# One-hot table selection through row-relative ids computed on ScalarE, with eight selected tables, and a reinterleaved schedule with split high/low matmul passes in the MLP

A Trainium2 kernel in raw Bass, reviewed for correctness before it was run.

## The reference

~~~python
import numpy as np
import jax
import jax.numpy as jnp
def _softmax(x, axis=-1):
    return jax.nn.softmax(x, axis=axis)
def _gelu(x):
    return jax.nn.gelu(x, approximate=True)
def _silu(x):
    return jax.nn.silu(x)
def _sigmoid(x):
    return jax.nn.sigmoid(x)
def _layernorm(x, axis=-1, eps=1e-05):
    m = jnp.mean(x, axis=axis, keepdims=True)
    v = jnp.var(x, axis=axis, keepdims=True)
    return (x - m) / jnp.sqrt(v + eps)
def _scatter_add(tgt, idx, src, axis=0):
    return tgt.at[idx].add(src)
def _segment_sum(src, seg, n):
    return jax.ops.segment_sum(src, seg, n)
kernel_name = 'mk_dlrm_tower_d1_rec_r8_e5555d'
def setup_inputs(seed: int=0):
    np.random.seed(seed)
    _w = jnp.asarray
    def _rec_inputs():
        import jax
        import jax.numpy as jnp
        _tk = jax.random.key(seed)
        ids = jnp.stack([jax.random.randint(jax.random.fold_in(_tk, 200 + f), (512,), 0, v, jnp.int32) for f, v in enumerate([1250, 12500, 125000, 1000, 1250, 12500, 1250, 12500, 1000, 1000, 12500, 1000, 12500, 1000, 1250, 1250, 1250, 12500, 1000, 1250, 12500, 1250, 1250, 1250, 12500, 1250])], axis=1)
        tbl_0 = 0.05 * jax.random.normal(jax.random.fold_in(_tk, 500 + 0), (1250, 128), jnp.float32)
        tbl_1 = 0.05 * jax.random.normal(jax.random.fold_in(_tk, 500 + 1), (12500, 128), jnp.float32)
        tbl_2 = 0.05 * jax.random.normal(jax.random.fold_in(_tk, 500 + 2), (125000, 128), jnp.float32)
        tbl_3 = 0.05 * jax.random.normal(jax.random.fold_in(_tk, 500 + 3), (1000, 128), jnp.float32)
        tbl_4 = 0.05 * jax.random.normal(jax.random.fold_in(_tk, 500 + 4), (1250, 128), jnp.float32)
        tbl_5 = 0.05 * jax.random.normal(jax.random.fold_in(_tk, 500 + 5), (12500, 128), jnp.float32)
        tbl_6 = 0.05 * jax.random.normal(jax.random.fold_in(_tk, 500 + 6), (1250, 128), jnp.float32)
        tbl_7 = 0.05 * jax.random.normal(jax.random.fold_in(_tk, 500 + 7), (12500, 128), jnp.float32)
        tbl_8 = 0.05 * jax.random.normal(jax.random.fold_in(_tk, 500 + 8), (1000, 128), jnp.float32)
        tbl_9 = 0.05 * jax.random.normal(jax.random.fold_in(_tk, 500 + 9), (1000, 128), jnp.float32)
        tbl_10 = 0.05 * jax.random.normal(jax.random.fold_in(_tk, 500 + 10), (12500, 128), jnp.float32)
        tbl_11 = 0.05 * jax.random.normal(jax.random.fold_in(_tk, 500 + 11), (1000, 128), jnp.float32)
        tbl_12 = 0.05 * jax.random.normal(jax.random.fold_in(_tk, 500 + 12), (12500, 128), jnp.float32)
        tbl_13 = 0.05 * jax.random.normal(jax.random.fold_in(_tk, 500 + 13), (1000, 128), jnp.float32)
        tbl_14 = 0.05 * jax.random.normal(jax.random.fold_in(_tk, 500 + 14), (1250, 128), jnp.float32)
        tbl_15 = 0.05 * jax.random.normal(jax.random.fold_in(_tk, 500 + 15), (1250, 128), jnp.float32)
        tbl_16 = 0.05 * jax.random.normal(jax.random.fold_in(_tk, 500 + 16), (1250, 128), jnp.float32)
        tbl_17 = 0.05 * jax.random.normal(jax.random.fold_in(_tk, 500 + 17), (12500, 128), jnp.float32)
        tbl_18 = 0.05 * jax.random.normal(jax.random.fold_in(_tk, 500 + 18), (1000, 128), jnp.float32)
        tbl_19 = 0.05 * jax.random.normal(jax.random.fold_in(_tk, 500 + 19), (1250, 128), jnp.float32)
        tbl_20 = 0.05 * jax.random.normal(jax.random.fold_in(_tk, 500 + 20), (12500, 128), jnp.float32)
        tbl_21 = 0.05 * jax.random.normal(jax.random.fold_in(_tk, 500 + 21), (1250, 128), jnp.float32)
        tbl_22 = 0.05 * jax.random.normal(jax.random.fold_in(_tk, 500 + 22), (1250, 128), jnp.float32)
        tbl_23 = 0.05 * jax.random.normal(jax.random.fold_in(_tk, 500 + 23), (1250, 128), jnp.float32)
        tbl_24 = 0.05 * jax.random.normal(jax.random.fold_in(_tk, 500 + 24), (12500, 128), jnp.float32)
        tbl_25 = 0.05 * jax.random.normal(jax.random.fold_in(_tk, 500 + 25), (1250, 128), jnp.float32)
        _rk = jax.random.fold_in(_tk, 7)
        r_dense = -0.000520686 + 1.00062 * jax.random.normal(jax.random.fold_in(_rk, 101), (512, 128), jnp.float32)
        W_top1 = 0.0456912 * jax.random.normal(jax.random.fold_in(_tk, 801), (479, 512), jnp.float32)
        W_top2 = 0.0441942 * jax.random.normal(jax.random.fold_in(_tk, 802), (512, 256), jnp.float32)
        W_top3 = 0.0625 * jax.random.normal(jax.random.fold_in(_tk, 803), (256, 1), jnp.float32)
        b_top1 = jnp.zeros((512,), jnp.float32)
        b_top2 = jnp.zeros((256,), jnp.float32)
        return (r_dense, ids, tbl_0, tbl_1, tbl_2, tbl_3, tbl_4, tbl_5, tbl_6, tbl_7, tbl_8, tbl_9, tbl_10, tbl_11, tbl_12, tbl_13, tbl_14, tbl_15, tbl_16, tbl_17, tbl_18, tbl_19, tbl_20, tbl_21, tbl_22, tbl_23, tbl_24, tbl_25, W_top1, b_top1, W_top2, b_top2, W_top3)
    r_dense, ids, tbl_0, tbl_1, tbl_2, tbl_3, tbl_4, tbl_5, tbl_6, tbl_7, tbl_8, tbl_9, tbl_10, tbl_11, tbl_12, tbl_13, tbl_14, tbl_15, tbl_16, tbl_17, tbl_18, tbl_19, tbl_20, tbl_21, tbl_22, tbl_23, tbl_24, tbl_25, W_top1, b_top1, W_top2, b_top2, W_top3 = _rec_inputs()
    def _L0_rec_setup():
        import jax, jax.numpy as jnp
        import numpy as np
        B, NUM_EMBS, D = (2048, 26, 128)
        key = jax.random.key(seed)
        k1, k2 = jax.random.split(key)
        dense = jax.random.normal(k1, (B, D), dtype=jnp.float32)
        embs = jax.random.normal(k2, (B, NUM_EMBS, D), dtype=jnp.float32)
        return {'dense': dense, 'embs': embs}
    _L0_rec_all = _L0_rec_setup()
    _L0_rec_in = {k: v for k, v in _L0_rec_all.items() if k in ()}
    del _L0_rec_all
    return {'r_dense': r_dense, 'ids': ids, 'tbl_0': tbl_0, 'tbl_1': tbl_1, 'tbl_2': tbl_2, 'tbl_3': tbl_3, 'tbl_4': tbl_4, 'tbl_5': tbl_5, 'tbl_6': tbl_6, 'tbl_7': tbl_7, 'tbl_8': tbl_8, 'tbl_9': tbl_9, 'tbl_10': tbl_10, 'tbl_11': tbl_11, 'tbl_12': tbl_12, 'tbl_13': tbl_13, 'tbl_14': tbl_14, 'tbl_15': tbl_15, 'tbl_16': tbl_16, 'tbl_17': tbl_17, 'tbl_18': tbl_18, 'tbl_19': tbl_19, 'tbl_20': tbl_20, 'tbl_21': tbl_21, 'tbl_22': tbl_22, 'tbl_23': tbl_23, 'tbl_24': tbl_24, 'tbl_25': tbl_25, 'W_top1': W_top1, 'b_top1': b_top1, 'W_top2': W_top2, 'b_top2': b_top2, 'W_top3': W_top3}
def reference(r_dense, ids, tbl_0, tbl_1, tbl_2, tbl_3, tbl_4, tbl_5, tbl_6, tbl_7, tbl_8, tbl_9, tbl_10, tbl_11, tbl_12, tbl_13, tbl_14, tbl_15, tbl_16, tbl_17, tbl_18, tbl_19, tbl_20, tbl_21, tbl_22, tbl_23, tbl_24, tbl_25, W_top1, b_top1, W_top2, b_top2, W_top3):
    import jax
    import jax.numpy as jnp
    def _L0_rec_ref(dense, embs):
        import jax, jax.numpy as jnp
        import numpy as np
        B, NUM_EMBS, D = (2048, 26, 128)
        T = jnp.concatenate([dense[:, None, :], embs], axis=1)
        N = T.shape[1]
        Z = jnp.einsum('bnd,bmd->bnm', T, T)
        iu0, iu1 = jnp.triu_indices(N, k=1)
        return Z[:, iu0, iu1]
    e = jnp.stack([tbl_0[ids[:, 0]], tbl_1[ids[:, 1]], tbl_2[ids[:, 2]], tbl_3[ids[:, 3]], tbl_4[ids[:, 4]], tbl_5[ids[:, 5]], tbl_6[ids[:, 6]], tbl_7[ids[:, 7]], tbl_8[ids[:, 8]], tbl_9[ids[:, 9]], tbl_10[ids[:, 10]], tbl_11[ids[:, 11]], tbl_12[ids[:, 12]], tbl_13[ids[:, 13]], tbl_14[ids[:, 14]], tbl_15[ids[:, 15]], tbl_16[ids[:, 16]], tbl_17[ids[:, 17]], tbl_18[ids[:, 18]], tbl_19[ids[:, 19]], tbl_20[ids[:, 20]], tbl_21[ids[:, 21]], tbl_22[ids[:, 22]], tbl_23[ids[:, 23]], tbl_24[ids[:, 24]], tbl_25[ids[:, 25]]], axis=1)
    z = _L0_rec_ref(r_dense, e)
    z = z.reshape(z.shape[0], -1)
    h = jnp.concatenate([z, r_dense], axis=1)
    h = jnp.maximum(h @ W_top1 + b_top1, 0.0)
    h = jnp.maximum(h @ W_top2 + b_top2, 0.0)
    y = h @ W_top3
    return y
_drawn_inputs = setup_inputs
def setup_inputs(seed=0):
    import zlib
    import numpy as np
    out = dict(_drawn_inputs(seed))
    spreads = {'b_top1': (0.0, 0.1), 'b_top2': (0.0, 0.1)}
    factors = {}
    for name, (base, spread) in spreads.items():
        noise = np.random.default_rng([zlib.crc32(name.encode()), seed]).standard_normal(out[name].shape)
        drawn = base * np.exp(spread * noise) if base else spread * noise
        out[name] = jnp.asarray(drawn.astype(out[name].dtype))
    for name, factor in factors.items():
        out[name] = (out[name] * factor).astype(out[name].dtype)
    return out
~~~

## The kernel before

This version passed the check below.

~~~python
import numpy as np
import concourse.bass as bass
from concourse import mybir
from contextlib import ExitStack
P = 128
B = 512
D = 128
TILES = B // P
ROWS = [1250, 12500, 125000, 1000, 1250, 12500, 1250, 12500, 1000, 1000, 12500, 1000, 12500,
        1000, 1250, 1250, 1250, 12500, 1000, 1250, 12500, 1250, 1250, 1250, 12500, 1250]
TABLES = len(ROWS)
FEATURES = TABLES + 1
HIDDEN1, HIDDEN2 = 512, 256
N1 = HIDDEN1 // P
SELECT_PARTS = 125
SELECTED_COUNT = 10
SELECTED = sorted((f for f in range(TABLES) if ROWS[f] <= 1250), key=lambda f: ROWS[f])[:SELECTED_COUNT]
GATHERED = [f for f in range(TABLES) if f not in SELECTED]
PLACES = [ROWS[f] // SELECT_PARTS for f in SELECTED]
MAX_PLACES = max(PLACES)
CHUNK0 = [sum(PLACES[:k]) for k in range(SELECTED_COUNT + 1)]
ROW_NO_AT = {n: sum(m for m in sorted(set(PLACES)) if m < n) for n in sorted(set(PLACES))}
GROUP = 4
GROUPS = -(-len(GATHERED) // GROUP)
SLOTS = 32
SLOT_FEATURE = [f + 1 for f in GATHERED] + [f + 1 for f in SELECTED] + [0]
DENSE_SLOT = FEATURES - 1
SELECT_SLOT0 = len(GATHERED)
MOVING = FEATURES - 1
FOUR = P // SLOTS
PRODUCT_COLS = FOUR * MOVING
PRODUCTS_PER_BANK = 4
BATCH_BANKS = 2
BATCH_PRODUCTS = BATCH_BANKS * PRODUCTS_PER_BANK
BATCHES = P // (BATCH_PRODUCTS * FOUR)
HALF = SLOTS // 2
WIDE = MOVING - HALF + 1
NARROW = HALF - 1
TAIL_COLUMNS = HALF - WIDE
BIAS_AT = WIDE * SLOTS
PACKED = 3 * P
assert BIAS_AT < PACKED and TAIL_COLUMNS * (TAIL_COLUMNS + 1) // 2 <= HALF
def packed_at(j):
    if j >= HALF:
        return SLOTS * (j - HALF)
    if j > TAIL_COLUMNS:
        w = HALF - j
        return SLOTS * w + HALF + w
    return HALF + j * (j - 1) // 2
PAIR_CHUNKS = PACKED // P
DENSE_CHUNK = PAIR_CHUNKS
CHUNKS1 = PAIR_CHUNKS + 1
ONEHOTS = 8
IDS_BUFFERS = 3
RAW_BUFFERS = 2
WEIGHT_LOADS = 3
WEIGHT_COLS = CHUNKS1 * HIDDEN1 // 2
LOADS = SELECTED_COUNT + WEIGHT_LOADS
def raw_landed_at(n):
    return sum(32 if m < SELECTED_COUNT else 16 for m in range(n % RAW_BUFFERS, n + 1, RAW_BUFFERS))
def schedule():
    g = 0
    for k in range(SELECTED_COUNT):
        yield "select", k
        if k == 1:
            yield "dense_in", 0
        while g * SELECTED_COUNT < 2 * GROUPS * (k + 1) and g < 2 * GROUPS:
            yield "rows", g
            g += 1
    def products(t, batches=range(BATCHES)):
        for n in batches:
            yield "products", BATCHES * t + n
    def rows(t, groups):
        for n in groups:
            yield "rows", GROUPS * t + n
    late = range(GROUPS // 2, GROUPS)
    early = range(GROUPS // 2)
    yield from products(0)
    yield "weights_in", 0
    yield "weights_in", 1
    yield "pack", 0
    yield from products(1, (0, 1))
    yield "dense", 0
    yield "pairsT", 0
    yield "layer1", 0
    yield "weights_in", 2
    yield from products(1, (2, 3))
    yield "pack", 1
    yield "hiddenT", 0
    yield from rows(2, early)
    yield "layer2", 0
    yield "dense", 1
    yield "pairsT", 1
    yield "layer1", 1
    yield from rows(2, late)
    yield "hiddenT", 1
    yield "layer2", 1
    yield from products(2)
    yield "pack", 2
    yield "dense", 2
    yield from rows(3, early)
    yield "pairsT", 2
    yield "layer1", 2
    yield "hiddenT", 2
    yield "layer2", 2
    yield from rows(3, late)
    yield from products(3)
    yield "pack", 3
    yield "dense", 3
    yield "pairsT", 3
    yield "layer1", 3
    yield "hiddenT", 3
    yield "layer2", 3
SCHEDULE = list(schedule())
def build(nc, idx, ids_by_table, dense_t, tables, w1, w2, b2, w3, out):
    fp32, fp32r, i32 = mybir.dt.float32, mybir.dt.float32r, mybir.dt.int32
    ALU, ACT = mybir.AluOpType, mybir.ActivationFunctionType
    with ExitStack() as ctx:
        def sb(name, shape, dt=fp32):
            return ctx.enter_context(nc.sbuf_tensor(name, shape, dt))
        def sem(name):
            return ctx.enter_context(nc.semaphore(name))
        idx_sb = sb("idx_sb", [P, TILES, TABLES], i32)
        ids_all = sb("ids_all", [P, IDS_BUFFERS, B], i32)
        row_no = sb("row_no", [P, sum(ROW_NO_AT) or 1])
        identity = sb("identity", [P, P])
        raw = sb("raw", [P, RAW_BUFFERS, MAX_PLACES * D])
        table_h = sb("table_h", [P, 2, MAX_PLACES, D], fp32r)
        table_l = sb("table_l", [P, 2, MAX_PLACES, D], fp32r)
        onehot = sb("onehot", [P, ONEHOTS, B], fp32r)
        rows = sb("rows", [P, 2, len(GATHERED), D])
        featT = sb("featT", [P, TILES, P // FOUR, FOUR, SLOTS])
        denseT = sb("denseT", [P, B])
        dense_h = sb("dense_h", [P, B], fp32r)
        dense_l = sb("dense_l", [P, B], fp32r)
        diag = sb("diag", [P, 2, MOVING, SLOTS])
        narrow = sb("narrow", [P, NARROW, SLOTS])
        packed = sb("packed", [P, 2, PACKED])
        pairs_h = sb("pairs_h", [P, PAIR_CHUNKS, P], fp32r)
        pairs_l = sb("pairs_l", [P, PAIR_CHUNKS, P], fp32r)
        w1_h = sb("w1_h", [P, CHUNKS1, HIDDEN1], fp32r)
        w1_l = sb("w1_l", [P, CHUNKS1, HIDDEN1], fp32r)
        w2_h = sb("w2_h", [P, N1, HIDDEN2], fp32r)
        w2_l = sb("w2_l", [P, N1, HIDDEN2], fp32r)
        b2_all = sb("b2_all", [P, HIDDEN2])
        w3_all = sb("w3_all", [P, HIDDEN2])
        h1 = sb("h1", [P, N1, P])
        h1T_h = sb("h1T_h", [P, N1, P], fp32r)
        h1T_l = sb("h1T_l", [P, N1, P], fp32r)
        h2 = sb("h2", [P, HIDDEN2])
        h2_w3 = sb("h2_w3", [P, HIDDEN2])
        y = sb("y", [P, TILES])
        sums = ctx.enter_context(nc.psum_tensor("sums", [P, 2, 512], fp32))
        rowsT = ctx.enter_context(nc.psum_tensor("rowsT", [P, GROUP, P], fp32))
        mlpT = ctx.enter_context(nc.psum_tensor("mlpT", [P, N1, P], fp32))
        gram = ctx.enter_context(nc.psum_tensor("gram", [P, 2 * BATCH_BANKS, 512], fp32))
        idx_landed = sem("idx_landed")
        ids_landed = [sem(f"ids_landed{k}") for k in range(IDS_BUFFERS)]
        raw_landed = [sem(f"raw_landed{k}") for k in range(RAW_BUFFERS)]
        dense_landed = sem("dense_landed")
        b2_landed = sem("b2_landed")
        w3_landed = sem("w3_landed")
        rows_landed = [sem(f"rows_landed{s}") for s in range(len(GATHERED))]
        identity_zeroed = sem("identity_zeroed")
        identity_ready = sem("identity_ready")
        row_no_ready = sem("row_no_ready")
        padding_set = sem("padding_set")
        packed_set = sem("packed_set")
        load_high = sem("load_high")
        load_low = sem("load_low")
        dense_copied = sem("dense_copied")
        dense_high = sem("dense_high")
        dense_low = sem("dense_low")
        onehot_built = sem("onehot_built")
        chunk_selected = sem("chunk_selected")
        selected_copied = sem("selected_copied")
        rows_turned = sem("rows_turned")
        rows_copied = sem("rows_copied")
        products_done = sem("products_done")
        diag_by_dve = sem("diag_by_dve")
        diag_by_act = sem("diag_by_act")
        wide_turned = sem("wide_turned")
        narrow_turned = sem("narrow_turned")
        packed_by_dve = sem("packed_by_dve")
        packed_by_act = sem("packed_by_act")
        pairs_turned = sem("pairs_turned")
        pairs_high = sem("pairs_high")
        pairs_low = sem("pairs_low")
        h1_summed = sem("h1_summed")
        h1_done = sem("h1_done")
        h1_turned = sem("h1_turned")
        h1_high = sem("h1_high")
        h1_low = sem("h1_low")
        h2_summed = sem("h2_summed")
        h2_biased = sem("h2_biased")
        y_done = sem("y_done")
        stored = [sem(f"stored{t}") for t in range(TILES)]
        def slot_view(slot):
            return featT[:, :, :, :, slot].rearrange("p t g b -> p t b g")
        def by_sample(x):
            return x.rearrange("p (t b g) -> p t b g", t=TILES, b=FOUR)
        def group_slots(m):
            return range(GROUP * (m % GROUPS), min(GROUP * (m % GROUPS) + GROUP, len(GATHERED)))
        def high_low(n):
            if n < SELECTED_COUNT:
                cols = PLACES[n] * D
                return [x[0:SELECT_PARTS, n % 2, 0:PLACES[n], :].rearrange("p r d -> p (r d)")
                        for x in (table_h, table_l)] + [SELECT_PARTS, cols]
            n -= SELECTED_COUNT
            if n < 2:
                half = CHUNKS1 // 2
                return [x[:, half * n:half * (n + 1), :].rearrange("p c n -> p (c n)")
                        for x in (w1_h, w1_l)] + [P, WEIGHT_COLS]
            return [x[:].rearrange("p c n -> p (c n)") for x in (w2_h, w2_l)] + [P, N1 * HIDDEN2]
        block = ctx.enter_context(nc.Block())
        @block.sync
        def _(sp):
            sp.dma_start(idx_sb[:], idx.rearrange("p (t f) -> p t f", t=TILES)).then_inc(idx_landed, 16)
            for n in range(LOADS):
                buf = n % RAW_BUFFERS
                if n >= RAW_BUFFERS:
                    sp.wait_ge(load_low, n - RAW_BUFFERS + 1)
                if n < SELECTED_COUNT:
                    cols = PLACES[n] * D
                    src = tables[SELECTED[n]].rearrange("(p r) d -> p (r d)", r=PLACES[n])
                    for lo, hi in ((0, 112), (112, SELECT_PARTS)):
                        sp.dma_start(raw[lo:hi, buf, 0:cols], src[lo:hi]).then_inc(raw_landed[buf], 16)
                    if n >= IDS_BUFFERS:
                        sp.wait_ge(onehot_built, CHUNK0[n - IDS_BUFFERS + 1])
                    sp.dma_start(ids_all[:, n % IDS_BUFFERS, :],
                                 ids_by_table[n:n + 1, :].broadcast_to([P, B])
                                 ).then_inc(ids_landed[n % IDS_BUFFERS], 16)
                elif n < SELECTED_COUNT + 2:
                    half = n - SELECTED_COUNT
                    sp.dma_start(raw[:, buf, 0:WEIGHT_COLS], w1[:, WEIGHT_COLS * half:WEIGHT_COLS * (half + 1)]
                                 ).then_inc(raw_landed[buf], 16)
                else:
                    sp.dma_start(raw[:, buf, 0:N1 * HIDDEN2], w2).then_inc(raw_landed[buf], 16)
                if n == 1:
                    sp.dma_start(denseT[:], dense_t).then_inc(dense_landed, 16)
            sp.dma_start(b2_all[:], b2.broadcast_to([P, HIDDEN2])).then_inc(b2_landed, 16)
            sp.dma_start(w3_all[:], w3.broadcast_to([P, HIDDEN2])).then_inc(w3_landed, 16)
            out_by_tile = out.rearrange("(t p) o -> t p o", p=P)
            for t in range(TILES):
                sp.wait_ge(y_done, t + 1)
                sp.dma_start(out_by_tile[t], y[:, t:t + 1]).then_inc(stored[t], 16)
            for t in range(TILES):
                sp.wait_ge(stored[t], 16)
        @block.gpsimd
        def _(pool):
            for n, at in ROW_NO_AT.items():
                nc.gpsimd.iota(row_no[:, at:at + n], pattern=[[1, n]], base=0, channel_multiplier=n,
                               allow_small_or_imprecise_dtypes=True).then_inc(row_no_ready, 1)
            nc.gpsimd.memset(identity[:], 0.0).then_inc(identity_zeroed, 1)
            pool.wait_ge(identity_zeroed, 1)
            nc.gpsimd.affine_select(out=identity[:], in_=identity[:], compare_op=ALU.not_equal, fill=1.0, base=0,
                                    pattern=[[-1, P]], channel_multiplier=1).then_inc(identity_ready, 1)
            pool.wait_ge(idx_landed, 16)
            for t in range(TILES):
                for s, f in enumerate(GATHERED):
                    if t >= 1:
                        pool.wait_ge(rows_landed[s], 16 * t)
                    if t >= 2:
                        pool.wait_ge(rows_turned, GROUPS * (t - 2) + s // GROUP + 1)
                    pool.indirect_dma_start(
                        rows[:, t % 2, s, :], None, tables[f],
                        bass.IndirectOffsetOnAxis(ap=idx_sb[:, t, f:f + 1], axis=0)).then_inc(rows_landed[s], 16)
        def copy_diagonal(copy, n, samples):
            t, batch, half = n // BATCHES, n % BATCHES, n % 2
            for b in samples:
                src = gram[SLOTS * b:SLOTS * (b + 1), BATCH_BANKS * half:BATCH_BANKS * (half + 1),
                           0:PRODUCTS_PER_BANK * PRODUCT_COLS]
                src = src.rearrange("p k (g b j) -> p j k g b", g=PRODUCTS_PER_BANK, b=FOUR)[:, :, :, :, b]
                dst = diag[SLOTS * b:SLOTS * (b + 1), t % 2, :, BATCH_PRODUCTS * batch:BATCH_PRODUCTS * (batch + 1)]
                last = copy(dst.rearrange("p j (k g) -> p j k g", k=BATCH_BANKS), src)
            return last
        def pack_narrow(copy, t, columns):
            for j in columns:
                last = copy(packed[:, t % 2, packed_at(j):packed_at(j) + j], narrow[:, j - 1, 0:j])
            return last
        @block.scalar
        def _(act):
            def load_in(n):
                high, _, parts, cols = high_low(n)
                act.wait_ge(raw_landed[n % RAW_BUFFERS], raw_landed_at(n))
                if 2 <= n < SELECTED_COUNT:
                    act.wait_ge(chunk_selected, CHUNK0[n - 1])
                nc.scalar.copy(high, raw[0:parts, n % RAW_BUFFERS, 0:cols]).then_inc(load_high, 1)
            load_in(0)
            load_in(1)
            for step, n in SCHEDULE:
                if step == "select":
                    act.wait_ge(chunk_selected, CHUNK0[n + 1])
                    nc.scalar.copy(slot_view(SELECT_SLOT0 + n), by_sample(sums[:, n % 2, :])
                                   ).then_inc(selected_copied, 1)
                    if n + 2 < SELECTED_COUNT:
                        load_in(n + 2)
                elif step == "dense_in":
                    act.wait_ge(dense_landed, 16)
                    nc.scalar.copy(dense_h[:], denseT[:]).then_inc(dense_high, 1)
                elif step == "weights_in":
                    load_in(SELECTED_COUNT + n)
                elif step == "rows":
                    slots = group_slots(n)
                    act.wait_ge(rows_turned, n + 1)
                    dst = featT[:, n // GROUPS, :, :, slots[0]:slots[-1] + 1]
                    nc.scalar.copy(dst.rearrange("p g b f -> p f b g"),
                                   rowsT[:, 0:len(slots), :].rearrange("p f (b g) -> p f b g", b=FOUR)
                                   ).then_inc(rows_copied, 1)
                elif step == "products":
                    act.wait_ge(products_done, n + 1)
                    if n // BATCHES >= 2:
                        act.wait_ge(narrow_turned, n // BATCHES - 1)
                    copy_diagonal(nc.scalar.copy, n, (2, 3)).then_inc(diag_by_act, 1)
                elif step == "pack":
                    act.wait_ge(narrow_turned, n + 1)
                    act.wait_ge(wide_turned, n + 1)
                    pack_narrow(nc.scalar.copy, n, range(1, HALF, 2)).then_inc(packed_by_act, 1)
                elif step == "pairsT":
                    act.wait_ge(pairs_turned, n + 1)
                    if n >= 1:
                        act.wait_ge(h1_summed, n)
                    nc.scalar.copy(pairs_h[:], mlpT[:, 0:PAIR_CHUNKS, :]).then_inc(pairs_high, 1)
                elif step == "layer1":
                    act.wait_ge(h1_summed, n + 1)
                    if n >= 1:
                        act.wait_ge(h1_turned, n)
                    nc.scalar.activation(h1[:].rearrange("p c b -> p (c b)"), sums[:, 0, :],
                                         ACT.Relu).then_inc(h1_done, 1)
                elif step == "hiddenT":
                    act.wait_ge(h1_turned, n + 1)
                    if n >= 1:
                        act.wait_ge(h2_summed, n)
                    nc.scalar.copy(h1T_h[:], mlpT[:]).then_inc(h1_high, 1)
        @block.vector
        def _(dve):
            def load_in(n):
                high, low, parts, cols = high_low(n)
                dve.wait_ge(load_high, n + 1)
                if 2 <= n < SELECTED_COUNT:
                    dve.wait_ge(chunk_selected, CHUNK0[n - 1])
                nc.vector.tensor_tensor(low, raw[0:parts, n % RAW_BUFFERS, 0:cols], high.bitcast(fp32),
                                        ALU.subtract).then_inc(load_low, 1)
            def build_onehots(k, places):
                for c in places:
                    n = CHUNK0[k] + c
                    if n >= ONEHOTS:
                        dve.wait_ge(chunk_selected, n - ONEHOTS + 1)
                    at = ROW_NO_AT[PLACES[k]] + c
                    nc.vector.tensor_scalar(onehot[0:SELECT_PARTS, n % ONEHOTS, :],
                                            ids_all[0:SELECT_PARTS, k % IDS_BUFFERS, :],
                                            row_no[0:SELECT_PARTS, at:at + 1], None,
                                            ALU.is_equal).then_inc(onehot_built, 1)
            nc.vector.memset(packed[:, :, BIAS_AT:], 0.0).then_inc(packed_set, 1)
            dve.wait_ge(packed_set, 1)
            nc.vector.memset(packed[:, :, BIAS_AT:BIAS_AT + 1], 1.0).then_inc(packed_set, 1)
            nc.vector.memset(featT[:].rearrange("p t g b s -> p (t g b) s")[:, :, FEATURES:SLOTS], 0.0).then_inc(padding_set, 1)
            dve.wait_ge(row_no_ready, len(ROW_NO_AT))
            load_in(0)
            for step, n in SCHEDULE:
                if step == "select":
                    dve.wait_ge(ids_landed[n % IDS_BUFFERS], 16 * (n // IDS_BUFFERS + 1))
                    middle = PLACES[n] // 2
                    build_onehots(n, range(middle))
                    if n + 1 < SELECTED_COUNT:
                        load_in(n + 1)
                    build_onehots(n, range(middle, PLACES[n]))
                elif step == "dense_in":
                    dve.wait_ge(dense_high, 1)
                    nc.vector.tensor_copy(slot_view(DENSE_SLOT), by_sample(denseT[:])).then_inc(dense_copied, 1)
                    nc.vector.tensor_tensor(dense_l[:], denseT[:], dense_h[:].bitcast(fp32),
                                            ALU.subtract).then_inc(dense_low, 1)
                elif step == "weights_in":
                    load_in(SELECTED_COUNT + n)
                elif step == "products":
                    dve.wait_ge(products_done, n + 1)
                    if n // BATCHES >= 2:
                        dve.wait_ge(narrow_turned, n // BATCHES - 1)
                    copy_diagonal(nc.vector.tensor_copy, n, (0, 1)).then_inc(diag_by_dve, 1)
                elif step == "pack":
                    dve.wait_ge(diag_by_dve, BATCHES * (n + 1))
                    dve.wait_ge(diag_by_act, BATCHES * (n + 1))
                    if n >= 2:
                        dve.wait_ge(pairs_turned, n - 1)
                    nc.vector.transpose(packed[:, n % 2, 0:BIAS_AT],
                                        diag[:, n % 2, HALF - 1:, :].rearrange("p j g -> p (j g)")
                                        ).then_inc(wide_turned, 1)
                    if n >= 1:
                        dve.wait_ge(packed_by_act, n)
                        dve.wait_ge(packed_by_dve, n)
                    nc.vector.transpose(narrow[:].rearrange("p j i -> p (j i)"),
                                        diag[:, n % 2, 0:HALF - 1, :].rearrange("p j g -> p (j g)")
                                        ).then_inc(narrow_turned, 1)
                    dve.wait_ge(wide_turned, n + 1)
                    dve.wait_ge(narrow_turned, n + 1)
                    pack_narrow(nc.vector.tensor_copy, n, range(2, HALF, 2)).then_inc(packed_by_dve, 1)
                elif step == "pairsT":
                    dve.wait_ge(pairs_high, n + 1)
                    if n >= 1:
                        dve.wait_ge(h1_summed, n)
                    nc.vector.tensor_tensor(pairs_l[:], mlpT[:, 0:PAIR_CHUNKS, :], pairs_h[:].bitcast(fp32),
                                            ALU.subtract).then_inc(pairs_low, 1)
                elif step == "hiddenT":
                    dve.wait_ge(h1_high, n + 1)
                    if n >= 1:
                        dve.wait_ge(h2_summed, n)
                    nc.vector.tensor_tensor(h1T_l[:], mlpT[:], h1T_h[:].bitcast(fp32),
                                            ALU.subtract).then_inc(h1_low, 1)
                elif step == "layer2":
                    if n == 0:
                        dve.wait_ge(b2_landed, 16)
                        dve.wait_ge(w3_landed, 16)
                    else:
                        dve.wait_ge(y_done, n)
                    dve.wait_ge(h2_summed, n + 1)
                    nc.vector.tensor_tensor(h2[:], sums[:, 1, 0:HIDDEN2], b2_all[:], ALU.add).then_inc(h2_biased, 1)
                    dve.wait_ge(h2_biased, n + 1)
                    nc.vector.scalar_tensor_tensor(h2_w3[:], h2[:], 0.0, w3_all[:], ALU.max, ALU.mult,
                                                   accum_out=y[:, n:n + 1]).then_inc(y_done, 1)
        @block.tensor
        def _(pe):
            def three_passes(dst, left_h, left_l, right_h, right_l, first, last):
                nc.tensor.matmul(dst, left_h, right_h, start=first, stop=False)
                nc.tensor.matmul(dst, left_h, right_l, start=False, stop=False)
                return nc.tensor.matmul(dst, left_l, right_h, start=False, stop=last)
            for step, n in SCHEDULE:
                if step == "select":
                    pe.wait_ge(load_low, n + 1)
                    if n >= 2:
                        pe.wait_ge(selected_copied, n - 1)
                    for c in range(PLACES[n]):
                        m = CHUNK0[n] + c
                        pe.wait_ge(onehot_built, m + 1)
                        hot = onehot[0:SELECT_PARTS, m % ONEHOTS, :]
                        nc.tensor.matmul(sums[:, n % 2, :], table_h[0:SELECT_PARTS, n % 2, c, :], hot,
                                         start=(c == 0), stop=False)
                        nc.tensor.matmul(sums[:, n % 2, :], table_l[0:SELECT_PARTS, n % 2, c, :], hot,
                                         start=False, stop=(c == PLACES[n] - 1)).then_inc(chunk_selected, 1)
                elif step == "rows":
                    t = n // GROUPS
                    if n == 0:
                        pe.wait_ge(identity_ready, 1)
                    else:
                        pe.wait_ge(rows_copied, n)
                    for i, s in enumerate(group_slots(n)):
                        pe.wait_ge(rows_landed[s], 16 * (t + 1))
                        last = nc.tensor.transpose(rowsT[:, i, :], rows[:, t % 2, s, :], identity[:])
                    last.then_inc(rows_turned, 1)
                elif step == "products":
                    t, batch = divmod(n, BATCHES)
                    if n == 0:
                        pe.wait_ge(selected_copied, SELECTED_COUNT)
                        pe.wait_ge(dense_copied, 1)
                        pe.wait_ge(padding_set, 1)
                    if batch == 0:
                        pe.wait_ge(rows_copied, GROUPS * (t + 1))
                    if n >= 2:
                        pe.wait_ge(diag_by_dve, n - 1)
                        pe.wait_ge(diag_by_act, n - 1)
                    for m in range(BATCH_PRODUCTS):
                        four = featT[:, t, BATCH_PRODUCTS * batch + m]
                        col = PRODUCT_COLS * (m % PRODUCTS_PER_BANK)
                        dst = gram[:, BATCH_BANKS * (n % 2) + m // PRODUCTS_PER_BANK, col:col + PRODUCT_COLS]
                        last = nc.tensor.matmul(dst, four.rearrange("p b s -> p (b s)"), four[:, :, 1:FEATURES], start=True, stop=True)
                    last.then_inc(products_done, 1)
                elif step == "dense":
                    if n == 0:
                        pe.wait_ge(dense_low, 1)
                        pe.wait_ge(load_low, SELECTED_COUNT + 2)
                    else:
                        pe.wait_ge(h1_done, n)
                    s = slice(P * n, P * (n + 1))
                    three_passes(sums[:, 0, :], dense_h[:, s], dense_l[:, s], w1_h[:, DENSE_CHUNK, :],
                                 w1_l[:, DENSE_CHUNK, :], True, False)
                elif step == "pairsT":
                    pe.wait_ge(packed_by_dve, n + 1)
                    pe.wait_ge(packed_by_act, n + 1)
                    if n == 0:
                        pe.wait_ge(packed_set, 2)
                    else:
                        pe.wait_ge(h1_low, n)
                    for c in range(PAIR_CHUNKS):
                        last = nc.tensor.transpose(mlpT[:, c, :], packed[:, n % 2, P * c:P * (c + 1)], identity[:])
                    last.then_inc(pairs_turned, 1)
                elif step == "layer1":
                    pe.wait_ge(pairs_low, n + 1)
                    for c in range(PAIR_CHUNKS):
                        last = three_passes(sums[:, 0, :], pairs_h[:, c, :], pairs_l[:, c, :], w1_h[:, c, :],
                                            w1_l[:, c, :], False, c == PAIR_CHUNKS - 1)
                    last.then_inc(h1_summed, 1)
                elif step == "hiddenT":
                    pe.wait_ge(h1_done, n + 1)
                    for c in range(N1):
                        last = nc.tensor.transpose(mlpT[:, c, :], h1[:, c, :], identity[:])
                    last.then_inc(h1_turned, 1)
                elif step == "layer2":
                    if n == 0:
                        pe.wait_ge(load_low, LOADS)
                    else:
                        pe.wait_ge(h2_biased, n)
                    pe.wait_ge(h1_low, n + 1)
                    for c in range(N1):
                        last = three_passes(sums[:, 1, 0:HIDDEN2], h1T_h[:, c, :], h1T_l[:, c, :], w2_h[:, c, :],
                                            w2_l[:, c, :], c == 0, c == N1 - 1)
                    last.then_inc(h2_summed, 1)
def pair_row(a, b):
    return a * (FEATURES - 1) - a * (a - 1) // 2 + (b - a - 1)
def arrange_w1(w, b):
    arranged = np.zeros((CHUNKS1 * P, HIDDEN1), w.dtype)
    for j in range(1, FEATURES):
        for i in range(j):
            arranged[packed_at(j) + i] = w[pair_row(*sorted((SLOT_FEATURE[i], SLOT_FEATURE[j])))]
    arranged[BIAS_AT] = b
    arranged[DENSE_CHUNK * P:] = w[FEATURES * (FEATURES - 1) // 2:]
    return arranged.reshape(CHUNKS1, P, HIDDEN1).transpose(1, 0, 2).reshape(P, CHUNKS1 * HIDDEN1)
def kernel(**inputs):
    import concourse.bacc as bacc
    from concourse.bass_utils import run_bass_kernel_spmd
    ids, dense = np.asarray(inputs["ids"]), np.asarray(inputs["r_dense"])
    w2 = np.asarray(inputs["W_top2"])
    host = {
        "idx": ids.reshape(TILES, P, TABLES).transpose(1, 0, 2).reshape(P, TILES * TABLES),
        "ids_by_table": ids.T[SELECTED],
        "dense_t": dense.T,
        **{f"tbl_{f}": np.asarray(inputs[f"tbl_{f}"]) for f in range(TABLES)},
        "w1": arrange_w1(np.asarray(inputs["W_top1"]), np.asarray(inputs["b_top1"])),
        "w2": w2.reshape(N1, P, HIDDEN2).transpose(1, 0, 2).reshape(P, N1 * HIDDEN2),
        "b2": np.asarray(inputs["b_top2"]).reshape(1, HIDDEN2),
        "w3": np.asarray(inputs["W_top3"]).reshape(1, HIDDEN2),
    }
    host = {name: np.ascontiguousarray(a) for name, a in host.items()}
    nc = bacc.Bacc("TRN2", target_bir_lowering=False, num_devices=1)
    aps = {name: nc.dram_tensor(name, a.shape, mybir.dt.from_np(a.dtype), kind="ExternalInput").ap()
           for name, a in host.items()}
    out = nc.dram_tensor("y_out", (B, 1), mybir.dt.float32, kind="ExternalOutput").ap()
    build(nc, aps["idx"], aps["ids_by_table"], aps["dense_t"], [aps[f"tbl_{f}"] for f in range(TABLES)],
          aps["w1"], aps["w2"], aps["b2"], aps["w3"], out)
    return run_bass_kernel_spmd(nc, [host], core_ids=[0]).results[0]["y_out"]
~~~

## The change

The one-hot build on VectorE becomes cheaper: ScalarE turns each table's ids into fp32 ids relative to the first row held by each partition, so VectorE compares against an immediate instead of a per-partition scalar. Two tables move from selection by matmul to the gather path, and table 0's load is issued from the ScalarE queue so that it starts alongside the id loads. In the MLP, the passes that use only high parts start as soon as those are copied, and the low passes wait for the subtraction. The next tile's products are placed between MLP steps so that TensorE has work while ScalarE and VectorE evacuate PSUM.

~~~diff
--- before.py
+++ after.py
@@ -12,15 +12,15 @@
 FEATURES = TABLES + 1
 HIDDEN1, HIDDEN2 = 512, 256
 N1 = HIDDEN1 // P
 SELECT_PARTS = 125
-SELECTED_COUNT = 10
+SELECTED_COUNT = 8
 SELECTED = sorted((f for f in range(TABLES) if ROWS[f] <= 1250), key=lambda f: ROWS[f])[:SELECTED_COUNT]
 GATHERED = [f for f in range(TABLES) if f not in SELECTED]
 PLACES = [ROWS[f] // SELECT_PARTS for f in SELECTED]
 MAX_PLACES = max(PLACES)
 CHUNK0 = [sum(PLACES[:k]) for k in range(SELECTED_COUNT + 1)]
-ROW_NO_AT = {n: sum(m for m in sorted(set(PLACES)) if m < n) for n in sorted(set(PLACES))}
+ROW0_AT = {n: at for at, n in enumerate(sorted(set(PLACES)))}
 GROUP = 4
 GROUPS = -(-len(GATHERED) // GROUP)
 SLOTS = 32
 SLOT_FEATURE = [f + 1 for f in GATHERED] + [f + 1 for f in SELECTED] + [0]
@@ -50,9 +50,9 @@
 PAIR_CHUNKS = PACKED // P
 DENSE_CHUNK = PAIR_CHUNKS
 CHUNKS1 = PAIR_CHUNKS + 1
 ONEHOTS = 8
-IDS_BUFFERS = 3
+IDS_BUFFERS = 2
 RAW_BUFFERS = 2
 WEIGHT_LOADS = 3
 WEIGHT_COLS = CHUNKS1 * HIDDEN1 // 2
 LOADS = SELECTED_COUNT + WEIGHT_LOADS
@@ -72,46 +72,31 @@
             yield "products", BATCHES * t + n
     def rows(t, groups):
         for n in groups:
             yield "rows", GROUPS * t + n
-    late = range(GROUPS // 2, GROUPS)
-    early = range(GROUPS // 2)
+    def between(t, steps):
+        for n, step in enumerate(steps):
+            yield from products(t + 1, (n,))
+            yield from step
+    mlp = lambda t: ([("dense", t), ("pairsT", t)], [("layer1", t)], [("hiddenT", t)], [("layer2", t)])
     yield from products(0)
     yield "weights_in", 0
     yield "weights_in", 1
     yield "pack", 0
-    yield from products(1, (0, 1))
-    yield "dense", 0
-    yield "pairsT", 0
-    yield "layer1", 0
     yield "weights_in", 2
-    yield from products(1, (2, 3))
+    yield from between(0, mlp(0))
     yield "pack", 1
-    yield "hiddenT", 0
-    yield from rows(2, early)
-    yield "layer2", 0
-    yield "dense", 1
-    yield "pairsT", 1
-    yield "layer1", 1
-    yield from rows(2, late)
-    yield "hiddenT", 1
-    yield "layer2", 1
-    yield from products(2)
+    yield from rows(2, range(GROUPS))
+    yield from between(1, mlp(1))
     yield "pack", 2
-    yield "dense", 2
-    yield from rows(3, early)
-    yield "pairsT", 2
-    yield "layer1", 2
-    yield "hiddenT", 2
-    yield "layer2", 2
-    yield from rows(3, late)
+    split = [0, 1, 2, 3, GROUPS]
+    for n, step in enumerate(mlp(2)):
+        yield from rows(3, range(split[n], split[n + 1]))
+        yield from step
     yield from products(3)
     yield "pack", 3
-    yield "dense", 3
-    yield "pairsT", 3
-    yield "layer1", 3
-    yield "hiddenT", 3
-    yield "layer2", 3
+    for step in mlp(3):
+        yield from step
 SCHEDULE = list(schedule())
 def build(nc, idx, ids_by_table, dense_t, tables, w1, w2, b2, w3, out):
     fp32, fp32r, i32 = mybir.dt.float32, mybir.dt.float32r, mybir.dt.int32
     ALU, ACT = mybir.AluOpType, mybir.ActivationFunctionType
@@ -121,9 +106,10 @@
         def sem(name):
             return ctx.enter_context(nc.semaphore(name))
         idx_sb = sb("idx_sb", [P, TILES, TABLES], i32)
         ids_all = sb("ids_all", [P, IDS_BUFFERS, B], i32)
-        row_no = sb("row_no", [P, sum(ROW_NO_AT) or 1])
+        ids_rel = sb("ids_rel", [P, IDS_BUFFERS, B])
+        minus_row0 = sb("minus_row0", [P, len(ROW0_AT)])
         identity = sb("identity", [P, P])
         raw = sb("raw", [P, RAW_BUFFERS, MAX_PLACES * D])
         table_h = sb("table_h", [P, 2, MAX_PLACES, D], fp32r)
         table_l = sb("table_l", [P, 2, MAX_PLACES, D], fp32r)
@@ -162,9 +148,10 @@
         w3_landed = sem("w3_landed")
         rows_landed = [sem(f"rows_landed{s}") for s in range(len(GATHERED))]
         identity_zeroed = sem("identity_zeroed")
         identity_ready = sem("identity_ready")
-        row_no_ready = sem("row_no_ready")
+        row0_ready = sem("row0_ready")
+        ids_rel_done = sem("ids_rel_done")
         padding_set = sem("padding_set")
         packed_set = sem("packed_set")
         load_high = sem("load_high")
         load_low = sem("load_low")
@@ -211,26 +198,30 @@
                 half = CHUNKS1 // 2
                 return [x[:, half * n:half * (n + 1), :].rearrange("p c n -> p (c n)")
                         for x in (w1_h, w1_l)] + [P, WEIGHT_COLS]
             return [x[:].rearrange("p c n -> p (c n)") for x in (w2_h, w2_l)] + [P, N1 * HIDDEN2]
+        def table_parts(n):
+            cols = PLACES[n] * D
+            src = tables[SELECTED[n]].rearrange("(p r) d -> p (r d)", r=PLACES[n])
+            return [(raw[lo:hi, n % RAW_BUFFERS, 0:cols], src[lo:hi]) for lo, hi in ((0, 112), (112, SELECT_PARTS))]
         block = ctx.enter_context(nc.Block())
         @block.sync
         def _(sp):
             sp.dma_start(idx_sb[:], idx.rearrange("p (t f) -> p t f", t=TILES)).then_inc(idx_landed, 16)
             for n in range(LOADS):
                 buf = n % RAW_BUFFERS
+                if n < SELECTED_COUNT:
+                    if n >= IDS_BUFFERS:
+                        sp.wait_ge(ids_rel_done, n - IDS_BUFFERS + 1)
+                    sp.dma_start(ids_all[:, n % IDS_BUFFERS, :], ids_by_table[n:n + 1, :].broadcast_to([P, B])
+                                 ).then_inc(ids_landed[n % IDS_BUFFERS], 16)
+                if n == 0:
+                    continue
                 if n >= RAW_BUFFERS:
                     sp.wait_ge(load_low, n - RAW_BUFFERS + 1)
                 if n < SELECTED_COUNT:
-                    cols = PLACES[n] * D
-                    src = tables[SELECTED[n]].rearrange("(p r) d -> p (r d)", r=PLACES[n])
-                    for lo, hi in ((0, 112), (112, SELECT_PARTS)):
-                        sp.dma_start(raw[lo:hi, buf, 0:cols], src[lo:hi]).then_inc(raw_landed[buf], 16)
-                    if n >= IDS_BUFFERS:
-                        sp.wait_ge(onehot_built, CHUNK0[n - IDS_BUFFERS + 1])
-                    sp.dma_start(ids_all[:, n % IDS_BUFFERS, :],
-                                 ids_by_table[n:n + 1, :].broadcast_to([P, B])
-                                 ).then_inc(ids_landed[n % IDS_BUFFERS], 16)
+                    for dst, src in table_parts(n):
+                        sp.dma_start(dst, src).then_inc(raw_landed[buf], 16)
                 elif n < SELECTED_COUNT + 2:
                     half = n - SELECTED_COUNT
                     sp.dma_start(raw[:, buf, 0:WEIGHT_COLS], w1[:, WEIGHT_COLS * half:WEIGHT_COLS * (half + 1)]
                                  ).then_inc(raw_landed[buf], 16)
@@ -247,11 +238,11 @@
             for t in range(TILES):
                 sp.wait_ge(stored[t], 16)
         @block.gpsimd
         def _(pool):
-            for n, at in ROW_NO_AT.items():
-                nc.gpsimd.iota(row_no[:, at:at + n], pattern=[[1, n]], base=0, channel_multiplier=n,
-                               allow_small_or_imprecise_dtypes=True).then_inc(row_no_ready, 1)
+            for n, at in ROW0_AT.items():
+                nc.gpsimd.iota(minus_row0[:, at:at + 1], pattern=[[1, 1]], base=0, channel_multiplier=-n,
+                               allow_small_or_imprecise_dtypes=True).then_inc(row0_ready, 1)
             nc.gpsimd.memset(identity[:], 0.0).then_inc(identity_zeroed, 1)
             pool.wait_ge(identity_zeroed, 1)
             nc.gpsimd.affine_select(out=identity[:], in_=identity[:], compare_op=ALU.not_equal, fill=1.0, base=0,
                                     pattern=[[-1, P]], channel_multiplier=1).then_inc(identity_ready, 1)
@@ -285,16 +276,28 @@
                 act.wait_ge(raw_landed[n % RAW_BUFFERS], raw_landed_at(n))
                 if 2 <= n < SELECTED_COUNT:
                     act.wait_ge(chunk_selected, CHUNK0[n - 1])
                 nc.scalar.copy(high, raw[0:parts, n % RAW_BUFFERS, 0:cols]).then_inc(load_high, 1)
-            load_in(0)
-            load_in(1)
+            def ids_in(k):
+                buf, at = k % IDS_BUFFERS, ROW0_AT[PLACES[k]]
+                act.wait_ge(ids_landed[buf], 16 * (k // IDS_BUFFERS + 1))
+                if k >= IDS_BUFFERS:
+                    act.wait_ge(onehot_built, CHUNK0[k - IDS_BUFFERS + 1])
+                nc.scalar.activation(ids_rel[0:SELECT_PARTS, buf, :], ids_all[0:SELECT_PARTS, buf, :], ACT.Identity,
+                                     bias=minus_row0[0:SELECT_PARTS, at:at + 1]).then_inc(ids_rel_done, 1)
+            for dst, src in table_parts(0):
+                act.dma_start(dst, src).then_inc(raw_landed[0], 16)
+            act.wait_ge(row0_ready, len(ROW0_AT))
+            for k in range(2):
+                ids_in(k)
+                load_in(k)
             for step, n in SCHEDULE:
                 if step == "select":
                     act.wait_ge(chunk_selected, CHUNK0[n + 1])
                     nc.scalar.copy(slot_view(SELECT_SLOT0 + n), by_sample(sums[:, n % 2, :])
                                    ).then_inc(selected_copied, 1)
                     if n + 2 < SELECTED_COUNT:
+                        ids_in(n + 2)
                         load_in(n + 2)
                 elif step == "dense_in":
                     act.wait_ge(dense_landed, 16)
                     nc.scalar.copy(dense_h[:], denseT[:]).then_inc(dense_high, 1)
@@ -345,22 +348,19 @@
                 for c in places:
                     n = CHUNK0[k] + c
                     if n >= ONEHOTS:
                         dve.wait_ge(chunk_selected, n - ONEHOTS + 1)
-                    at = ROW_NO_AT[PLACES[k]] + c
                     nc.vector.tensor_scalar(onehot[0:SELECT_PARTS, n % ONEHOTS, :],
-                                            ids_all[0:SELECT_PARTS, k % IDS_BUFFERS, :],
-                                            row_no[0:SELECT_PARTS, at:at + 1], None,
+                                            ids_rel[0:SELECT_PARTS, k % IDS_BUFFERS, :], float(c), None,
                                             ALU.is_equal).then_inc(onehot_built, 1)
             nc.vector.memset(packed[:, :, BIAS_AT:], 0.0).then_inc(packed_set, 1)
             dve.wait_ge(packed_set, 1)
             nc.vector.memset(packed[:, :, BIAS_AT:BIAS_AT + 1], 1.0).then_inc(packed_set, 1)
             nc.vector.memset(featT[:].rearrange("p t g b s -> p (t g b) s")[:, :, FEATURES:SLOTS], 0.0).then_inc(padding_set, 1)
-            dve.wait_ge(row_no_ready, len(ROW_NO_AT))
             load_in(0)
             for step, n in SCHEDULE:
                 if step == "select":
-                    dve.wait_ge(ids_landed[n % IDS_BUFFERS], 16 * (n // IDS_BUFFERS + 1))
+                    dve.wait_ge(ids_rel_done, n + 1)
                     middle = PLACES[n] // 2
                     build_onehots(n, range(middle))
                     if n + 1 < SELECTED_COUNT:
                         load_in(n + 1)
@@ -418,12 +418,17 @@
                     nc.vector.scalar_tensor_tensor(h2_w3[:], h2[:], 0.0, w3_all[:], ALU.max, ALU.mult,
                                                    accum_out=y[:, n:n + 1]).then_inc(y_done, 1)
         @block.tensor
         def _(pe):
-            def three_passes(dst, left_h, left_l, right_h, right_l, first, last):
-                nc.tensor.matmul(dst, left_h, right_h, start=first, stop=False)
-                nc.tensor.matmul(dst, left_h, right_l, start=False, stop=False)
-                return nc.tensor.matmul(dst, left_l, right_h, start=False, stop=last)
+            def passes(dst, chunks, left_h, left_l, right_h, right_l, low_ready, first=True, last=True):
+                for c in chunks:
+                    nc.tensor.matmul(dst, left_h[:, c, :], right_h[:, c, :], start=first and c == chunks[0], stop=False)
+                    nc.tensor.matmul(dst, left_h[:, c, :], right_l[:, c, :], start=False, stop=False)
+                pe.wait_ge(*low_ready)
+                for c in chunks:
+                    end = nc.tensor.matmul(dst, left_l[:, c, :], right_h[:, c, :], start=False,
+                                           stop=last and c == chunks[-1])
+                return end
             for step, n in SCHEDULE:
                 if step == "select":
                     pe.wait_ge(load_low, n + 1)
                     if n >= 2:
@@ -468,11 +473,12 @@
                         pe.wait_ge(dense_low, 1)
                         pe.wait_ge(load_low, SELECTED_COUNT + 2)
                     else:
                         pe.wait_ge(h1_done, n)
-                    s = slice(P * n, P * (n + 1))
-                    three_passes(sums[:, 0, :], dense_h[:, s], dense_l[:, s], w1_h[:, DENSE_CHUNK, :],
-                                 w1_l[:, DENSE_CHUNK, :], True, False)
+                    w = [x[:, DENSE_CHUNK, :] for x in (w1_h, w1_l)]
+                    d = [x[:, P * n:P * (n + 1)] for x in (dense_h, dense_l)]
+                    for part, (left, right) in enumerate(((d[0], w[0]), (d[0], w[1]), (d[1], w[0]))):
+                        nc.tensor.matmul(sums[:, 0, :], left, right, start=(part == 0), stop=False)
                 elif step == "pairsT":
                     pe.wait_ge(packed_by_dve, n + 1)
                     pe.wait_ge(packed_by_act, n + 1)
                     if n == 0:
@@ -482,13 +488,11 @@
                     for c in range(PAIR_CHUNKS):
                         last = nc.tensor.transpose(mlpT[:, c, :], packed[:, n % 2, P * c:P * (c + 1)], identity[:])
                     last.then_inc(pairs_turned, 1)
                 elif step == "layer1":
-                    pe.wait_ge(pairs_low, n + 1)
-                    for c in range(PAIR_CHUNKS):
-                        last = three_passes(sums[:, 0, :], pairs_h[:, c, :], pairs_l[:, c, :], w1_h[:, c, :],
-                                            w1_l[:, c, :], False, c == PAIR_CHUNKS - 1)
-                    last.then_inc(h1_summed, 1)
+                    pe.wait_ge(pairs_high, n + 1)
+                    passes(sums[:, 0, :], range(PAIR_CHUNKS), pairs_h, pairs_l, w1_h, w1_l,
+                           low_ready=(pairs_low, n + 1), first=False).then_inc(h1_summed, 1)
                 elif step == "hiddenT":
                     pe.wait_ge(h1_done, n + 1)
                     for c in range(N1):
                         last = nc.tensor.transpose(mlpT[:, c, :], h1[:, c, :], identity[:])
@@ -497,13 +501,11 @@
                     if n == 0:
                         pe.wait_ge(load_low, LOADS)
                     else:
                         pe.wait_ge(h2_biased, n)
-                    pe.wait_ge(h1_low, n + 1)
-                    for c in range(N1):
-                        last = three_passes(sums[:, 1, 0:HIDDEN2], h1T_h[:, c, :], h1T_l[:, c, :], w2_h[:, c, :],
-                                            w2_l[:, c, :], c == 0, c == N1 - 1)
-                    last.then_inc(h2_summed, 1)
+                    pe.wait_ge(h1_high, n + 1)
+                    passes(sums[:, 1, 0:HIDDEN2], range(N1), h1T_h, h1T_l, w2_h, w2_l,
+                           low_ready=(h1_low, n + 1)).then_inc(h2_summed, 1)
 def pair_row(a, b):
     return a * (FEATURES - 1) - a * (a - 1) // 2 + (b - a - 1)
 def arrange_w1(w, b):
     arranged = np.zeros((CHUNKS1 * P, HIDDEN1), w.dtype)
~~~

## The check

The check is the build for the chip, then a run in the instruction-level simulator with its race detector on. The run must end, and the outputs must be finite and agree with the reference within bounds. The ways it can end:

A. it passes
B. a data race: two accesses to the same memory (SBUF, PSUM or DRAM) that nothing orders, a PSUM bank conflict among them
C. a semaphore race: a wait that different increments can meet, or an increment or clear that is not ordered with a wait and can change what the wait sees
D. deadlock or hang: instructions wait on each other for ever, whether the build finds the cycle, the simulator stops, or the run times out
E. NaN or inf turns up in an output or on the way
F. wrong values: finite, but they differ from the reference by more than the check allows
G. a read of memory that was never written or still holds another tile's data, or an access out of bounds
H. the build refuses the kernel: no space, an operand or instruction that the hardware rules do not allow, or a check of the builder such as low-precision accumulation
I. the chip stops the program with an error

## The review, before the run

**Constants.** `SELECTED` is six 1000-row tables plus tables 0 and 4. `PLACES` is six 8s and two 10s, and `CHUNK0` ends at 68. `GATHERED` has 18 entries and `GROUPS` is 5; the last group has two slots. `group_slots`, `rowsT[:, 0:len(slots), :]` and the `featT` slice all follow that length. Selected slots are 18 to 25, dense is 26, padding is 27 to 31. The `rows` loop emits all ten groups by k = 7.

**Ids ring (new).** SP refills `ids_all[n % 2]` after `sp.wait_ge(ids_rel_done, n - IDS_BUFFERS + 1)`, which means `ids_in(n-2)` has finished reading. That step itself waited on `ids_landed`, so successive increments of `ids_landed` are ordered too. `ids_in(k)` overwrites `ids_rel[k % 2]` after `onehot_built` reaches `CHUNK0[k-1]`, so every one-hot of table k-2 is built. DVE reads after `ids_rel_done >= n + 1`. Only partitions 0 to 124 are written and read.

**Values.** `minus_row0` is -n·p, and `ids_rel` is id - n·p, compared with c. This equals the old test id == n·p + c. All integers are small and exact in fp32. The int32 activation input with an fp32 `[125,1]` bias and a negative iota multiplier are new operand forms. ScalarE computes in fp32, so no precision is lost, but a builder refusal is the open risk.

**raw_landed[0] from two queues.** Load 0 is issued by ACT (2 × 16), and loads 2, 4 and 6 by SP. SP's load 2 waits `load_low >= 1`. That follows `load_high`, which follows ACT's wait for 32, so the later increments cannot meet the first wait. For load 8 `raw_landed_at` gives 4·32 + 16 = 144, which matches the DMAs. SP's `continue` at n = 0 skips only the table load.

**Deadlock in selection.** At `select` k, ACT needs `onehot_built >= CHUNK0[k+1]`, which is implied by its own `chunk_selected` wait. It also needs SP's load k+2, which waits `load_low >= k+1`; DVE did that in step k-1 or at the start. DVE's `load_in(k+2)` in step k+1 needs only ACT's step k. The last one-hots of a 10-place table need just two chunks of the same table, and PE can run those. Closed.

**Gather.** `GROUPS * (t - 2) + s // GROUP + 1` follows the new `GROUPS`. `rows` has 18 slots, and each `rows_landed[s]` serializes its own DMAs.

**Split passes.** `layer1` starts on `pairs_high`, reads `pairs_h`, and waits `pairs_low` before touching `pairs_l`. `hiddenT` overwrites `mlpT` only after `h1_done`, which follows that wait, so DVE's read of `mlpT` is finished. `pairsT` n waits `h1_low >= n`. `layer2` does the same with `h1_high` and `h1_low`. `pairs_h` and `pairs_l` are refilled after `h1_summed >= n`; `h1T_h` and `h1T_l` after `h2_summed >= n`.

**PSUM groups.** The `dense` group opens bank `sums[:, 0]` with `start=(part == 0)`, and `layer1` continues it with `first=False`. The products and transposes between them go to `gram`, `mlpT` and `rowsT`, all other banks, so no start flag clears the open group (the Trainium skill, "PSUM — Partial Sum Buffer"). `dense` n waits `h1_done >= n`, and `layer2` waits `h2_biased >= n`.

**Schedule.** Products n waits `diag_by_* >= n-1`, satisfied by earlier steps. Products 8 needs `rows_copied >= 15`, and `rows(2)` precedes it. Products 12 needs 20; the `split` list covers all five groups. `diag` reuse is still guarded by `narrow_turned`. All engines walk the same list, and every wait points to an earlier step or earlier within the step.

**Space.** SBUF comes to about 195,900 bytes per partition, under the 208 KiB the skill gives ("SBUF — State Buffer"). PSUM still uses eight banks.

**Least trust:** the `ACT.Identity` activation on int32 ids, as an operand form; next, `raw_landed[0]` shared by two DMA queues.

A 86%, B 3%, C 3%, D 2%, E 0.5%, F 2%, G 0.5%, H 2.5%, I 0.5%

Forecast: A.

## The result

The version passed the check.

## Which parts matter

Each of these was run through the same check:

- the change without its part at lines 422 to 505 (from `def three_passes(dst, left_h, left_l, right_h, right_l, first, last):`) of the kernel before: passed the check

## Why

The version passes. The one run with a part left out kept the old `three_passes` and also passed. So the new selection path and schedule hold with either form of the MLP passes. No run takes out the selection change or the schedule change by itself, so what follows on those is read from the code.

**Relative ids.** The old compare was id against a row number from `row_no`; the new one compares `ids_rel` with `float(c)`. `channel_multiplier=-n` with `[[1, 1]]` puts -n·p in each partition, so id - n·p equals c exactly when id equals n·p + c. All values are small integers, exact in fp32. A positive multiplier would have left every id of n or more without a match (not run).

**The two id rings.** SP refills `ids_all` after `sp.wait_ge(ids_rel_done, n - IDS_BUFFERS + 1)`, so ScalarE has finished reading id list n-2. ScalarE refills `ids_rel` after `act.wait_ge(onehot_built, CHUNK0[k - IDS_BUFFERS + 1])`, so every one-hot of table k-2 is built. In the loop that wait is already implied: `ids_in(n + 2)` stands behind `act.wait_ge(chunk_selected, CHUNK0[n + 1])`, and TensorE waits for each one-hot before it counts the chunk. Moving the call ahead of that wait and dropping its own wait would let ScalarE overwrite ids still being compared (not run).

**`raw_landed[0]` fed from two queues.** ScalarE issues load 0, two DMAs worth 32, and waits for 32. SP's load 2 into the same buffer waits `load_low >= 1`. That increment follows `load_high`, which follows ScalarE's wait, so no later DMA can help meet the first wait. The totals agree: load 8 expects 4·32 + 16 = 144. `continue` at n = 0 skips only the table load that ScalarE issues. Without it, load 0 would go out twice into one buffer on one semaphore (not run).

**Progress in selection.** In code order ScalarE calls `ids_in` and `load_in` for table n+2 in `select` n. VectorE needs them for table n+2 no earlier than `load_in(n + 1)` of step n+1. SP's table load n+2 waits `load_low >= n + 1`, which VectorE reaches in step n-1 or before the loop. None of these waits points forward.

**Split passes.** Layer 1 now starts on `pairs_high`, while VectorE still reads `mlpT` to make `pairs_l`. The matmuls write `sums[:, 0, :]`, another bank. `pe.wait_ge(*low_ready)` stands before the first read of `left_l`, and the increment sits on the last low matmul. So `h1_summed` also says that `pairs_low` was met, and `hiddenT` may overwrite `mlpT`. Placing that wait after the second loop would have let TensorE read `pairs_l` before VectorE had written it (not run).

**The open group.** `dense` opens the sum with `start=(part == 0)` and `stop=False`; layer 1 continues with `first=False`. Since `first` defaults to True, leaving out the argument would restart the group and lose the dense share (not run). On TensorE, the steps placed between `dense` and `layer1` of one tile write only `gram`, `mlpT` and `rowsT`.

**Schedule and counts.** With 18 gathered tables `GROUPS` is 5, and `split = [0, 1, 2, 3, GROUPS]` emits all five groups before products of tile 3, which wait for 20 copies. A fixed end of 4 would leave that wait unmet (not run). SBUF comes to 195,896 bytes per partition.

The evidence does not settle which of the redundant waits are needed, nor whether the change is faster.

## On a chip

The pass leaves open how the chip converts the int32 `ids_all` operand inside the `ACT.Identity` activation: the Trainium skill, "ScalarE: Activation LUTs", gives fp32 internal compute but does not mention int32 inputs. How closely the chip's fp32r matmuls match the simulated ones also rests on nothing shown.

## The review in hindsight

The forecast was right. The deciding steps were the chain for the shared semaphore, "so the later increments cannot meet the first wait", and the order in the split passes, where "`layer1` starts on `pairs_high`, reads `pairs_h`, and waits `pairs_low` before touching `pairs_l`". Both follow from quoted waits and counts.

The place named as least trusted, the int32 activation operand, could not be closed from the code; the check accepted it in both runs.

One sentence is broader than the work behind it: "All engines walk the same list, and every wait points to an earlier step or earlier within the step." SP and the gather loop do not walk `SCHEDULE`. The review did trace SP's table loads, and it noted that the gather follows the new `GROUPS`, but it did not write out the gather's `rows_turned` wait trip by trip: for t = 3 it reaches no further than the turns of tile 1, which are in the list before the first products.

## What to carry to other kernels

When a buffer gets a converted copy, check two rings separately: before the raw one is refilled, that the converter and any other reader of it have finished, and before the converted one is refilled, that its last consumer has. When a matmul group is split so that part of it starts earlier, check that the late operand's wait stands before its first read, that the final increment sits on the last matmul, and that the start flag is still given only once. When one load moves to another queue but keeps its semaphore, follow the chain from the first wait to the next increment, and recount the totals.
